# Start-up rework: weight loads split by head group, first LayerNorm and first two rotary sine products moved to the vector engine, causal-mask matmuls merged

A Trainium2 kernel in raw Bass, reviewed for correctness before it was run.

## The reference

~~~python
import numpy as np
import jax
import jax.numpy as jnp
def _softmax(x, axis=-1):
    return jax.nn.softmax(x, axis=axis)
def _gelu(x):
    return jax.nn.gelu(x, approximate=True)
def _silu(x):
    return jax.nn.silu(x)
def _sigmoid(x):
    return jax.nn.sigmoid(x)
def _layernorm(x, axis=-1, eps=1e-05):
    m = jnp.mean(x, axis=axis, keepdims=True)
    v = jnp.var(x, axis=axis, keepdims=True)
    return (x - m) / jnp.sqrt(v + eps)
def _scatter_add(tgt, idx, src, axis=0):
    return tgt.at[idx].add(src)
def _segment_sum(src, seg, n):
    return jax.ops.segment_sum(src, seg, n)
kernel_name = 'mk_seq_preln_d1_jaxref_r4_cd75f1'
def setup_inputs(seed: int=0):
    np.random.seed(seed)
    _w = jnp.asarray
    def _L0_attn_setup():
        import jax, jax.numpy as jnp
        import numpy as np
        B, N, H = (1, 1024, 512)
        NH, HD = (16, H // 16)
        WINDOW = 1024
        EPS = 1e-06
        THETA = 10000.0
        NEG = -1e+30
        def rmsnorm(x, w):
            var = jnp.mean(jnp.square(x.astype(jnp.float32)), axis=-1, keepdims=True)
            return (x * jax.lax.rsqrt(var + EPS)).astype(w.dtype) * w
        def rotate_half(x):
            x1, x2 = (x[..., :x.shape[-1] // 2], x[..., x.shape[-1] // 2:])
            return jnp.concatenate((-x2, x1), axis=-1)
        key = jax.random.key(seed)
        k1, k2, k3 = jax.random.split(key, 3)
        x = jax.random.normal(k1, (B, N, H), dtype=jnp.float32)
        w_qkv = jax.random.normal(k2, (H, 3 * H), dtype=jnp.float32) * (1.0 / np.sqrt(H))
        w_out = jax.random.normal(k3, (H, H), dtype=jnp.float32) * (1.0 / np.sqrt(H))
        q_gamma = jnp.ones((HD,), dtype=jnp.float32)
        k_gamma = jnp.ones((HD,), dtype=jnp.float32)
        return {'x': x, 'w_qkv': w_qkv, 'w_out': w_out, 'q_gamma': q_gamma, 'k_gamma': k_gamma}
    _L0_attn_in = _L0_attn_setup()
    def _L0_ffn_setup():
        import jax, jax.numpy as jnp
        import numpy as np
        BLOCK = 128
        MAXVAL = 448.0
        def _quant_dequant(x_flat):
            xb = x_flat.reshape(-1, BLOCK)
            s = jnp.max(jnp.abs(xb), axis=1, keepdims=True) / MAXVAL
            q = (xb / s).astype(jnp.float8_e4m3fn)
            return (q.astype(jnp.float32) * s).reshape(x_flat.shape)
        key = jax.random.key(seed)
        k1, k2 = jax.random.split(key)
        B, T, D, OUT = (4, 1024, 512, 512)
        x = jax.random.normal(k1, (B, T, D), dtype=jnp.float32)
        limit = float(np.sqrt(6.0 / (D + OUT)))
        weight = jax.random.uniform(k2, (OUT, D), minval=-limit, maxval=limit, dtype=jnp.float32)
        return {'x': x, 'weight': weight}
    _L0_ffn_in = _L0_ffn_setup()
    _d = {'L0_attn_x': _L0_attn_in['x'], 'L0_attn_w_qkv': _L0_attn_in['w_qkv'], 'L0_attn_w_out': _L0_attn_in['w_out'], 'L0_attn_q_gamma': _L0_attn_in['q_gamma'], 'L0_attn_k_gamma': _L0_attn_in['k_gamma'], 'L0_ffn_weight': _L0_ffn_in['weight']}
    _x0 = _d['L0_attn_x']
    _d['L0_attn_x'] = jax.random.normal(jax.random.fold_in(jax.random.key(seed), 1), (4, 512, 512), dtype=_x0.dtype)
    del _x0
    return _d
def reference(L0_attn_x, L0_attn_w_qkv, L0_attn_w_out, L0_attn_q_gamma, L0_attn_k_gamma, L0_ffn_weight):
    def _L0_attn_ref(x, w_qkv, w_out, q_gamma, k_gamma):
        import jax, jax.numpy as jnp
        import numpy as np
        B, N, H = (1, 1024, 512)
        NH, HD = (16, H // 16)
        WINDOW = 1024
        EPS = 1e-06
        THETA = 10000.0
        NEG = -1e+30
        def rmsnorm(x, w):
            var = jnp.mean(jnp.square(x.astype(jnp.float32)), axis=-1, keepdims=True)
            return (x * jax.lax.rsqrt(var + EPS)).astype(w.dtype) * w
        def rotate_half(x):
            x1, x2 = (x[..., :x.shape[-1] // 2], x[..., x.shape[-1] // 2:])
            return jnp.concatenate((-x2, x1), axis=-1)
        b, n, _ = x.shape
        qkv = jnp.einsum('bnh,hm->bnm', x, w_qkv)
        q, k, v = jnp.split(qkv, 3, axis=-1)
        q = q.reshape(b, n, NH, HD).transpose(0, 2, 1, 3)
        k = k.reshape(b, n, NH, HD).transpose(0, 2, 1, 3)
        v = v.reshape(b, n, NH, HD).transpose(0, 2, 1, 3)
        q = rmsnorm(q, q_gamma)
        k = rmsnorm(k, k_gamma)
        inv_freq = 1.0 / THETA ** (jnp.arange(0, HD, 2, dtype=jnp.float32) / HD)
        t = jnp.arange(n, dtype=jnp.float32)
        freqs = t[:, None] * inv_freq[None, :]
        emb = jnp.concatenate((freqs, freqs), axis=-1)
        cos = jnp.cos(emb)[None, None, :, :]
        sin = jnp.sin(emb)[None, None, :, :]
        q = q * cos + rotate_half(q) * sin
        k = k * cos + rotate_half(k) * sin
        kv_len = k.shape[-2]
        q_idx = jnp.arange(n)[:, None] + (kv_len - n)
        k_idx = jnp.arange(kv_len)[None, :]
        mask = (q_idx >= k_idx) & (q_idx - k_idx <= WINDOW)
        scores = jnp.einsum('bhqd,bhkd->bhqk', q, k) / np.sqrt(HD)
        scores = jnp.where(mask[None, None, :, :], scores, NEG)
        attn = jax.nn.softmax(scores, axis=-1)
        out = jnp.einsum('bhqk,bhkd->bhqd', attn, v)
        out = out.transpose(0, 2, 1, 3).reshape(b, n, H)
        return jnp.einsum('bnh,hm->bnm', out, w_out)
    def _L0_ffn_ref(x, weight):
        import jax, jax.numpy as jnp
        import numpy as np
        BLOCK = 128
        MAXVAL = 448.0
        def _quant_dequant(x_flat):
            xb = x_flat.reshape(-1, BLOCK)
            s = jnp.max(jnp.abs(xb), axis=1, keepdims=True) / MAXVAL
            q = (xb / s).astype(jnp.float8_e4m3fn)
            return (q.astype(jnp.float32) * s).reshape(x_flat.shape)
        B, T, D = x.shape
        x_deq = _quant_dequant(x.reshape(-1)).reshape(B * T, D)
        w_deq = _quant_dequant(weight.reshape(-1)).reshape(weight.shape)
        out = x_deq @ w_deq.T
        return out.reshape(B, T, -1)
    x = L0_attn_x
    x = x + _L0_attn_ref(_layernorm(x, axis=-1), L0_attn_w_qkv, L0_attn_w_out, L0_attn_q_gamma, L0_attn_k_gamma)
    x = x + _L0_ffn_ref(_layernorm(x, axis=-1), L0_ffn_weight)
    return x
_drawn_inputs = setup_inputs
def setup_inputs(seed=0):
    import zlib
    import numpy as np
    out = dict(_drawn_inputs(seed))
    spreads = {'L0_attn_q_gamma': (1.0, 0.2), 'L0_attn_k_gamma': (1.0, 0.551)}
    factors = {}
    for name, (base, spread) in spreads.items():
        noise = np.random.default_rng([zlib.crc32(name.encode()), seed]).standard_normal(out[name].shape)
        drawn = base * np.exp(spread * noise) if base else spread * noise
        out[name] = jnp.asarray(drawn.astype(out[name].dtype))
    for name, factor in factors.items():
        out[name] = (out[name] * factor).astype(out[name].dtype)
    return out
~~~

## The kernel before

This version passed the check below.

Parts that the change does not touch are left out, as marked.

~~~python
from contextlib import ExitStack
import numpy as np
import concourse.bass as bass
from concourse import mybir
ALU = mybir.AluOpType
ACT = mybir.ActivationFunctionType
AX = mybir.AxisListType
F32 = mybir.dt.float32
F32R = mybir.dt.float32r
BF16 = mybir.dt.bfloat16
I32 = mybir.dt.int32
P = 128
B, N, D = 4, 512, 512
HD = 32
HALF = HD // 2
HG = P // HD
G = D // P
TT = N // P
QKV_G = 3 * P
SPLIT_ROWS = 3 * HD
SHIFT_ROW = SPLIT_ROWS
LN_EPS = 1e-5
RMS_EPS = 1e-6
THETA = 10000.0
NEG = -1e30
# ... lines 26 to 28 left out
EXPONENT_BITS = 0x7F800000
SM_SCALE = 1.0 / float(np.sqrt(HD))
S_UNITS = ([(0, (0, 1, 2, 3))] + [(1, (0, 1)), (1, (2, 3))]
           + [(2, (j,)) for j in range(HG)] + [(3, (j,)) for j in range(HG)])
NS = len(S_UNITS)
ST_UNITS = ([[(j, 0, 0)] for j in range(HG)]
            + [[(j, 1, 0), (j, 3, N - P)] for j in range(HG)]
            + [[(j, 2, 0), (j + 1, 2, N // 2)] for j in (0, 2)])
NST = len(ST_UNITS)
STACKS = 6
QC = 8
QC_V = 6
OUT_AT = {(0, 3): 0, (0, 4): 1, (1, 0): 2, (1, 1): 3}
H_AT = ((), (), (0, 1), (2, 3), ())
Q8_AT = (0, 3)
FFN_AT = (1, 4)
SCORES_AT = (0, 1, 2, 4, 5, 6, 7, 9, 10, 11, 12)
MAX_AT = 14
# ... lines 47 to 55 left out
def build_program(nc, x, w_qkv, w_out, q_gamma, k_gamma, w_ffn, rope, out):
    with ExitStack() as ctx:
        def sb(name, shape, dt=F32):
            return ctx.enter_context(nc.sbuf_tensor(name, shape, dt))
        def ps(name, shape, dt=F32):
            return ctx.enter_context(nc.psum_tensor(name, shape, dt))
        def sem(name):
            return ctx.enter_context(nc.semaphore(name))
# ... lines 64 to 96 left out
        qkT_lo = sb("qkT_lo", [P, 2, N], F32R)
        q_stack = sb("q_stack", [P, 2, HG, N], F32R)
        k_stack = sb("k_stack", [P, 2, HG, N], F32R)
        bounce = nc.dram_tensor("bounce", (2, 2, 2, P, N), F32, kind="Internal").ap()
        rowmax = sb("rowmax", [P, 2, HG * TT])
        negmax = sb("negmax", [HG * TT, P], F32R)
        prob = sb("prob", [P, NST, N])
        den_r = sb("den_r", [P, N // HD])
# ... lines 105 to 115 left out
        rscl = sb("rscl", [P, G])
        y = sb("y", [P, D])
        mag = sb("mag", [P, D])
        q8 = sb("q8", [P, 2, D], BF16)
        q8T = sb("q8T", [P, G, P], F32R)
        gp = [ps(f"gp{i}", [P, 512]) for i in range(2)]
        sp_ = [ps(f"sp{i}", [P, 512]) for i in range(2)]
        tp = [ps(f"tp{i}", [P, 512]) for i in range(2)]
        pv = ps("pv", [P, 512])
        dn = ps("dn", [P, 512])
        slot = gp + sp_
        s_wload = [sem(f"w_loaded{i}") for i in range(G)]
        s_tload = sem("tables_loaded")
        s_const = sem("constants_ready")
        s_ident = sem("identity_ready")
        s_pool_c = sem("constants_step")
        s_const_v = sem("vector_constants_ready")
        s_fold = sem("tables_folded")
        s_whi = sem("wqkv_hi_ready")
        s_wlo = sem("wqkv_lo_ready")
        s_wout_ld = sem("wout_loaded")
        s_wout_hi = sem("wout_hi_ready")
        s_wout_lo = sem("wout_lo_ready")
        s_wffn_ld = sem("wffn_loaded")
        s_wq = sem("wffn_quant_step")
# ... lines 141 to 146 left out
        s_var = sem("ln_var_eps")
        s_rs = sem("ln_rstd")
        s_nm = sem("ln_shift")
        s_h = sem("h_ready")
        s_hT = sem("h_transposed")
        s_hT_hi = sem("hT_hi_ready")
# ... lines 153 to 156 left out
        s_sq = sem("squares_ready")
        s_ss = sem("square_sums")
        s_ssv = sem("mean_squares")
        s_rrs = sem("head_rstd")
# ... lines 161 to 195 left out
        s_bounce = [sem(f"bounce_written{i}") for i in range(2)]
        wq_stage = [prob[:, 3 * i:3 * i + 3, :].rearrange("p a n -> p (a n)") for i in range(3)]
        wq_stage.append(x1[:, 0:3, :].rearrange("p a n -> p (a n)"))
        wffn_stage = [x1[:, 3, :], prob[:, 9, :], att[:], v[:, 3].rearrange("p t n -> p (t n)")]
        def of_groups(w, lo, hi):
            return w.rearrange("p (c n) -> p c n", c=3)[:, :, lo * P:hi * P]
        W_PARTS = ((0, 1), (1, 2), (2, G))
        def f(ap):
            return ap.bitcast(F32)
        def quant_bufs(t, tail=False):
            if tail and t >= 2:
                return prob[:, 2 * t, :], prob[:, 2 * t + 1, :]
            return (xh[:, 2, :], xh[:, 3, :]) if t % 2 else (y[:], mag[:])
        def summed(n):
            return n + 1
        def batches(eng, body):
            body(0, True, False)
            with eng.Fori(1, B - 1) as b:
                body(b, False, False)
            body(B - 1, False, True)
        block = ctx.enter_context(nc.Block())
        @block.sync
        def _(q):
            x_t = x.rearrange("b (t p) d -> b p t d", p=P)
            out_t = out.rearrange("b (t p) d -> b t p d", p=P)
            def stack(s, hg):
                for i, (src, ready) in enumerate(((qkT_hi, s_qk_hi), (qkT_lo, s_qk_lo))):
                    q.wait_ge(ready, 2 * (s + 1))
                    q.dma_start(bounce[hg % 2, i].rearrange("c p n -> p c n"), f(src[:])).then_inc(s_bounce[i], 16)
                for r, i in ((0, 0), (1, 0), (2, 0), (2, 1), (1, 1), (0, 1)):
                    part = int((r, i) in ((2, 0), (1, 1)))
                    q.wait_ge(s_bounce[part], 16 * (s + 1))
                    q.dma_start(f((q_stack, k_stack)[i][r * HD:(r + 1) * HD, hg % 2, :, :]),
                                bounce[hg % 2, part, i].rearrange("(j p) n -> p j n", p=HD)).then_inc(s_stack, 16)
            def store(p, tiles):
                for t in tiles:
                    q.wait_ge(s_acc, summed(G * (4 * p + t + 1)))
                    q.dma_start(out_t[bass.ds(p, 1), t].rearrange("o p d -> p (o d)"),
                                x1[:, t, :]).then_inc(s_out, 16)
            q.dma_start(xh[:], x_t[0]).then_inc(s_x, 16)
            for i in range(G):
                q.dma_start(wq_stage[i], w_qkv[i * P:(i + 1) * P, :]).then_inc(s_wload[i], 16)
            q.dma_start(table, rope).then_inc(s_tload, 16)
            q.dma_start(gamma[:, 0, :], q_gamma.rearrange("(o n) -> o n", o=1).to_broadcast([P, HD])).then_inc(s_tload, 16)
            q.dma_start(gamma[:, 1, :], k_gamma.rearrange("(o n) -> o n", o=1).to_broadcast([P, HD])).then_inc(s_tload, 16)
            for t in range(TT):
                q.dma_start(wffn_stage[t], w_ffn[t * P:(t + 1) * P, :]).then_inc(s_wffn_ld, 16)
            stack(0, 0)
            def body(b, first, last):
                for hg in range(G):
                    s = 4 * b + hg
                    if not (last and hg == 3):
                        stack(s + 1, (hg + 1) % G)
                    if first and hg == 0:
# ... lines 250 to 262 left out
        def _(pe):
            def split_product(dst, a_hi, a_lo, w_hi, w_lo, n):
                for i in range(n):
                    pe.matmul(dst, a_hi(i), w_hi(i), start=(i == 0), stop=False)
                    pe.matmul(dst, a_hi(i), w_lo(i), start=False, stop=False)
                    mm = pe.matmul(dst, a_lo(i), w_hi(i), start=False, stop=(i == n - 1))
                return mm
            def banks_free(s):
                pe.wait_ge(s_mneg, s + 1)
                pe.wait_ge(s_raw, min(TT * (s + 3), TT * G * B) if isinstance(s, int) else TT * (s + 3))
            def step_start(b, hg, first, last):
# ... lines 274 to 276 left out
                if first and hg == 0:
                    pe.wait_ge(s_wffn_lo, G - 1)
                    pe.wait_ge(s_wlo, G * len(W_PARTS))
                    return
                banks_free(s - 1)
# ... lines 282 to 291 left out
            def transpose_h(b, t):
                pe.wait_ge(s_h, TT * b + t + 1)
                if isinstance(b, int) and b == 0:
                    pass
# ... lines 296 to 300 left out
                for g in range(G):
                    mm = pe.transpose(slot[t][:, g * P:(g + 1) * P], xh[:, t, g * P:(g + 1) * P], ident[:])
                mm.then_inc(s_hT, 1)
            def project(s, hg, t, blocks=range(G)):
# ... lines 305 to 310 left out
                for i in blocks:
                    pe.matmul(dst, a_hi[:, i, :], w_hi[:, i], start=(i == 0), stop=False)
                    pe.matmul(dst, a_hi[:, i, :], w_lo[:, i], start=False, stop=False)
                    mm = pe.matmul(dst, a_lo[:, i, :], w_hi[:, i], start=False, stop=(i == G - 1))
                if blocks[-1] == G - 1:
                    mm.then_inc(s_qkv, 1)
# ... lines 317 to 321 left out
                    for t in range(TT):
                        mm = pe.transpose(tp[i][:, t * P:(t + 1) * P], rot[:, t, i * P:(i + 1) * P], ident[:])
                    mm.then_inc(s_qkT, 1)
            def scores(s, hg, u):
                t, heads = S_UNITS[u]
                if u == 0:
                    pe.wait_ge(s_stack, 16 * STACKS * (s + 1))
                if not (isinstance(s, int) and s == 0 and u < 2):
                    pe.wait_ge(s_max, NS * s + u - 1)
                bank = sp_[(NS * hg + u) % 2]
                q_st, k_st = q_stack[0:SPLIT_ROWS, hg % 2], k_stack[0:SPLIT_ROWS, hg % 2]
                width = (t + 1) * P
                for i in range(len(heads)):
                    pe.matmul(bank[:, i * width + t * P:(i + 1) * width], ident_bf[:], mask_q[:], start=(i == 0), stop=False,
                              skip_group_check=True)
                for i, j in enumerate(heads):
                    lo = i * width
                    mm = pe.matmul(bank[:, lo:lo + width], q_st[:, j, t * P:(t + 1) * P],
                                   k_st[:, j, 0:width], start=False, stop=True,
                                   skip_group_check=True)
                mm.then_inc(s_S, 1)
            def transpose_max(s, hg):
                pe.wait_ge(s_max, NS * (s + 1))
                pe.transpose(sp_[0][0:HG * TT, 0:P], rowmax[:, hg % 2, :], ident[:]).then_inc(s_mT, 1)
            def t_scores(s, hg, v, more1):
                if v == 0:
                    pe.wait_ge(s_m, 16 * (s + 1))
                if v < 2 and more1:
                    pe.wait_ge(s_qk_lo, 2 * (s + 1) + v + 1)
                else:
                    pe.wait_ge(s_exp, NST * s + v - 1)
                bank = tp[v % 2]
                q_st, k_st = q_stack[0:SHIFT_ROW + 1, hg % 2], k_stack[0:SHIFT_ROW + 1, hg % 2]
                for i, (j, kt, lo) in enumerate(ST_UNITS[v]):
                    pe.matmul(bank[:, lo:lo + P], ident_bf[:], mask_k[:], start=(i == 0), stop=False,
                              skip_group_check=True)
                for j, kt, lo in ST_UNITS[v]:
                    width = N - kt * P
                    mm = pe.matmul(bank[:, lo:lo + width], k_st[:, j, kt * P:(kt + 1) * P],
                                   q_st[:, j, kt * P:N], start=False, stop=True,
                                   skip_group_check=True)
                mm.then_inc(s_T, 1)
            def attend(s, hg, units, need, first_chunk, last_chunk, sums=(False, True)):
                pe.wait_ge(s_exp, NST * s + need)
                if first_chunk and not (isinstance(s, int) and s == 0):
                    pe.wait_ge(s_att, s)
                by_kt = {}
                for u in units:
                    for j, kt, lo in ST_UNITS[u]:
                        by_kt.setdefault(kt, []).append((u, j, lo))
                for sum_only in sums:
                    dst = dn if sum_only else pv
                    for n, (kt, parts) in enumerate(by_kt.items()):
                        for u, j, lo in parts:
                            c = slice(j * HD, (j + 1) * HD)
                            lhs = ones[:] if sum_only else v[:, hg, kt, j * HD:(j + 1) * HD]
                            mm = pe.matmul(dst[c, kt * P:N], lhs, prob[:, u, lo:lo + N - kt * P],
                                           start=(kt == 0), stop=(last_chunk and n == len(by_kt) - 1),
                                           skip_group_check=True)
                if True in sums:
                    mm.then_inc(s_pv, 1)
            def out_proj(p, t, s):
# ... lines 384 to 403 left out
            def ffn(p, t):
                n = TT * p + t
                pe.wait_ge(s_qTc, n + 1)
                for g in range(G):
# ... lines 408 to 412 left out
                    pe.matmul(bank[:], q8T[:, g, :], wffn_hi[:, g, :], start=True, stop=False)
                    pe.matmul(bank[:], q8T[:, g, :], wffn_lo[:, g, :], start=False, stop=True).then_inc(s_ff, 1)
            def transpose_wffn(t):
                pe.wait_ge(s_wq, (QC + 1) * (t + 1))
# ... lines 417 to 498 left out
        def _(act):
# ... lines 500 to 505 left out
            def copy_qkv(s, hg, t):
# ... lines 507 to 509 left out
                if t == 0 and not (isinstance(s, int) and s < 4):
                    act.wait_ge(s_pv, 3 * (s - 3))
                act.copy(qk[:, t, :], gp[t % 2][:, 0:2 * P]).then_inc(s_qk, 1)
                act.copy(v[:, hg, t, :], gp[t % 2][:, 2 * P:3 * P]).then_inc(s_raw, 1)
            def square(s):
                act.wait_ge(s_qk, TT * (s + 1))
                if isinstance(s, int) and s == 0:
                    act.wait_ge(s_fold, 6)
                act.activation(tmp[:], qk[:], ACT.Square).then_inc(s_sq, 1)
            def qk_hi(s):
                for i in range(2):
                    act.wait_ge(s_qkT, 2 * s + i + 1)
                    if i == 0 and not (isinstance(s, int) and s == 0):
                        act.wait_ge(s_bounce[0], 16 * s)
                    act.copy(qkT_hi[:, i, :], tp[i][:]).then_inc(s_qk_hi, 1)
            def exp(s, v):
                act.wait_ge(s_T, NST * s + v + 1)
                if not (isinstance(s, int) and s == 0) and v in (0, 4, 8):
                    act.wait_ge(s_pv, 3 * (s - 1) + v // 4 + 1)
                act.activation(prob[:, v, :], tp[v % 2][:], ACT.Exp, scale=SM_SCALE).then_inc(s_exp, 1)
            def att_hi(s, hg):
                act.wait_ge(s_att, s + 1)
                act.copy(attT_hi[:, hg, :], att[:]).then_inc(s_att_hi, 1)
            def ln_apply(b):
                act.wait_ge(s_nm, b + 1)
                for t in range(TT):
                    act.activation(xh[:, t, :], xh[:, t, :], ACT.Identity, bias=ln_nm[:, t:t + 1],
                                   scale=ln_rs[:, t:t + 1]).then_inc(s_h, 1)
            def ffn_ln_apply(p, t, tail=False):
                act.wait_ge(s_fnm, p + 1)
                dst, _ = quant_bufs(t, tail)
                if tail and t == 2:
                    act.wait_ge(s_pv, 3 * G * B)
                act.activation(dst, x1[:, t, :], ACT.Identity, bias=f_nm[:, t:t + 1],
                               scale=f_rs[:, t:t + 1]).then_inc(s_h2, 1)
            def wffn_split_hi(t):
                act.wait_ge(s_wq_T, t + 1)
# ... lines 547 to 560 left out
            def body(b, first, last):
                for hg in range(G):
                    s = 4 * b + hg
                    more2 = not (last and hg >= 2)
                    if hg == 0 and not last:
                        act.wait_ge(s_hT, TT * (b + 1))
                        act.dma_start(xh[:], x_t[bass.ds(b + 1, 1)].rearrange("o p t d -> p (o t) d")).then_inc(s_x, 16)
                    if hg >= 2 and not first:
                        ffn_ln_apply(b - 1, 2 * (hg - 2))
# ... lines 570 to 579 left out
                    if not (first and hg == 0):
                        act.wait_ge(s_m, 16 * s)
                    act.mul(negmax[:], sp_[0][0:HG * TT, 0:P], -1.0).then_inc(s_mneg, 1)
                    act.wait_ge(s_mneg, s + 1)
                    act.dma_start(f(q_stack[SHIFT_ROW:SHIFT_ROW + 1, hg % 2, :, :]), f(negmax[:])).then_inc(s_m, 16)
# ... lines 585 to 592 left out
                            att_hi(s - 1, (hg - 1) % G)
                    if hg == 0 and not last:
                        ln_apply(b + 1)
                    if first and hg == 1:
                        act.wait_ge(s_wout_ld, 16)
                        act.copy(wout_hi[:], x1[:]).then_inc(s_wout_hi, 1)
                    if hg > 0:
                        if hg == 1 and not first:
                            act.wait_ge(s_op, TT * b)
                        att_hi(s - 1, (hg - 1) % G)
            def split_hi(lo, hi, i):
                act.copy(of_groups(wqkv_hi[:, i, :], lo, hi), of_groups(wq_stage[i], lo, hi)).then_inc(s_whi, 1)
            ln_apply(0)
            for i in range(G):
                act.wait_ge(s_wload[i], 16)
                split_hi(*W_PARTS[0], i)
                h_hi(0, i)
            for part in (1, 2):
                for i in range(G):
                    split_hi(*W_PARTS[part], i)
            for t in range(TT):
                copy_qkv(0, 0, t)
            square(0)
            for t in range(TT):
                copy_qkv(1, 1, t)
            qk_hi(0)
            square(1)
            for t in range(TT - 1):
                wffn_split_hi(t)
            act.wait_ge(s_wlo, G * len(W_PARTS))
            batches(act, body)
            att_hi(G * B - 1, 3)
            for t in range(TT):
                ffn_ln_apply(B - 1, t, True)
            for t in range(TT):
                q8_copy(B - 1, t)
        @block.vector
        def _(dve):
            def ln_stats(b):
                dve.wait_ge(s_x, 16 * (b + 1))
                for t in range(TT):
                    dve.bn_stats(ln_st[:, t, :], xh[:, t, :]).then_inc(s_st, 1)
                dve.wait_ge(s_st, TT * (b + 1))
                dve.tensor_copy(wait_v[:], ones[:, 0:1])
                for t in range(TT):
                    dve.bn_aggr(ln_mv[:, t, :], ln_st[:, t, :]).then_inc(s_mv, 1)
                dve.wait_ge(s_mv, TT * (b + 1))
                dve.tensor_scalar(ln_var[:], ln_mv[:, :, 1], LN_EPS, None, ALU.add).then_inc(s_var, 1)
            def ln_shift(b):
                dve.wait_ge(s_rs, b + 1)
                dve.scalar_tensor_tensor(out=ln_nm[:], in0=ln_mv[:, :, 0], scalar=-1.0, in1=ln_rs[:],
                                         op0=ALU.mult, op1=ALU.mult).then_inc(s_nm, 1)
            def h_lo(b, tiles):
                for t in tiles:
                    dve.wait_ge(s_hT_hi, TT * b + t + 1)
                    dve.tensor_tensor(hT_lo[:, t, :, :].rearrange("p g n -> p (g n)"), slot[t][:],
                                      f(hT_hi[:, t, :, :]).rearrange("p g n -> p (g n)"),
                                      ALU.subtract).then_inc(s_hT_lo, 1)
            def square_sums(s):
                dve.wait_ge(s_sq, s + 1)
                dve.tensor_reduce(ss[:], tmp[:].rearrange("p t (h n) -> p (t h) n", n=HD), AX.X, ALU.add).then_inc(s_ss, 1)
                dve.wait_ge(s_ss, s + 1)
                dve.tensor_scalar(ssv[:], ss[:], 1.0 / HD, RMS_EPS, ALU.mult, ALU.add).then_inc(s_ssv, 1)
            def rotated(s):
                dve.wait_ge(s_sin, 4 * (s + 1))
                dve.wait_ge(s_cos, 2 * (s + 1))
                dve.tensor_tensor(rot[:], rot[:], tmp[:], ALU.add).then_inc(s_rsum, 1)
            def qk_lo(s):
                for i in range(2):
                    dve.wait_ge(s_qk_hi, 2 * s + i + 1)
                    if i == 0 and not (isinstance(s, int) and s == 0):
                        dve.wait_ge(s_bounce[1], 16 * s)
                    dve.tensor_tensor(qkT_lo[:, i, :], tp[i][:], f(qkT_hi[:, i, :]), ALU.subtract).then_inc(s_qk_lo, 1)
            def row_max(s, hg, u):
                if u == 0 and not (isinstance(s, int) and s < 2):
# ... lines 668 to 672 left out
                src = sp_[(NS * hg + u) % 2][:, 0:w * len(heads)].rearrange("p (j n) -> p j n", n=w)
                dve.tensor_reduce(m[:, heads[0]:heads[-1] + 1, t], src, AX.X, ALU.max).then_inc(s_max, 1)
            def normalise(s, k):
                if k == 0:
# ... lines 677 to 683 left out
                elif k == 2:
                    dve.wait_ge(s_dr, s + 1)
                    dve.transpose(att[:], den_r[:].unsqueeze(2).to_broadcast([P, N // HD, HD])).then_inc(s_db, 1)
                else:
                    dve.wait_ge(s_db, s + 1)
                    dve.tensor_tensor(att[:], pv[:], att[:], ALU.mult).then_inc(s_att, 1)
            def quantise(k, src, scale, done, at, y=y[:], mag=mag[:]):
                blk = src.rearrange("p (g n) -> p g n", g=G)
                if k > 0:
                    dve.wait_ge(done, at + k)
                if k == 0:
                    i = dve.tensor_reduce(amax[:], blk, AX.X, ALU.max, apply_absolute_value=True)
# ... lines 696 to 704 left out
                else:
                    i = dve.tensor_scalar(mag, mag, FP8_MIN_NORMAL, ROUND_4BIT, ALU.max, ALU.mult)
                i.then_inc(done, 1)
            def ffn_moments(p):
                dve.wait_ge(s_fst, 9 * p + TT)
# ... lines 710 to 714 left out
            def ffn_shift(p):
                dve.wait_ge(s_frs, p + 1)
                dve.scalar_tensor_tensor(out=f_nm[:], in0=f_mv[:, :, 0], scalar=-1.0, in1=f_rs[:],
                                         op0=ALU.mult, op1=ALU.mult).then_inc(s_fnm, 1)
            def ffn_quant(p, t, k, tail=False):
                if k == 0:
                    dve.wait_ge(s_h2, TT * p + t + 1)
                val, step = quant_bufs(t, tail)
                quantise(k, val, scl[:, t, :], s_q[t], QC * p, val, step)
            def ffn_sum(p, t):
                n = TT * p + t
                for g in range(G):
# ... lines 727 to 730 left out
                    dve.scalar_tensor_tensor(out=a, in0=slot[ffn_bank(t, g)][:], scalar=scl[:, t, g:g + 1],
                                             in1=a, op0=ALU.mult, op1=ALU.add).then_inc(s_acc, 1)
            def out_sum(p, t):
                if t == 0:
# ... lines 735 to 740 left out
            def wffn_quant(t):
# ... lines 742 to 748 left out
                dve.wait_ge(s_wq, at + QC_V + 1)
                dve.tensor_tensor(y[:], y[:], mag[:], ALU.subtract).then_inc(s_wq, 1)
                dve.wait_ge(s_wq, at + QC)
                dve.tensor_tensor(wffn_stage[t].rearrange("p (g n) -> p g n", g=G), y[:].rearrange("p (g n) -> p g n", g=G),
                                  scl[:, 0, :].unsqueeze(2).to_broadcast([P, G, P]), ALU.mult).then_inc(s_wq, 1)
                dve.wait_ge(s_wq, at + QC + 1)
            def wffn_split(t):
                dve.wait_ge(s_wffn_hi, t + 1)
                cols = slice(t * P, (t + 1) * P)
                dve.tensor_tensor(wffn_lo[:, :, cols], slot[t][:].rearrange("p (g n) -> p g n", g=G),
                                  f(wffn_hi[:, :, cols]), ALU.subtract).then_inc(s_wffn_lo, 1)
            def body(b, first, last):
                for hg in range(G):
# ... lines 762 to 787 left out
                    if hg == 0 and not last:
                        ln_shift(b + 1)
                    if quant:
                        ffn_sum(b - 1, quant[0])
                    if more2:
                        rotated(s + 2)
                    if hg == 0 and not first:
                        for t in (0, 1):
                            out_sum(b - 1, t)
                            ffn_stats(b - 1, t)
                    if first and hg == 2:
                        dve.wait_ge(s_wout_hi, 1)
                        dve.tensor_tensor(wout_lo[:], x1[:], f(wout_hi[:]), ALU.subtract).then_inc(s_wout_lo, 1)
                    if hg == 1:
                        if not first:
                            for t in (2, 3):
                                out_sum(b - 1, t)
                                ffn_stats(b - 1, t)
                            ffn_moments(b - 1)
                        if not last:
                            h_lo(b + 1, range(TT))
                    if quant:
                        ffn_sum(b - 1, quant[1])
            dve.memset(ones[:], 1.0).then_inc(s_const_v, 1)
            dve.wait_ge(s_const_v, 1)
            dve.memset(wait_v[:], 0.0).then_inc(s_acc, 1)
            for i in range(2):
                dve.memset(q8[:, i, 0:2], 0.0).then_inc(s_qT, 1)
            ln_stats(0)
            ln_shift(0)
            h_lo(0, range(TT))
            def split_lo(part):
                lo, hi = W_PARTS[part]
                for i in range(G):
                    dve.wait_ge(s_whi, G * part + i + 1)
                    dve.tensor_tensor(of_groups(wqkv_lo[:, i, :], lo, hi), of_groups(wq_stage[i], lo, hi),
                                      f(of_groups(wqkv_hi[:, i, :], lo, hi)), ALU.subtract).then_inc(s_wlo, 1)
            split_lo(0)
            split_lo(1)
            dve.wait_ge(s_tload, 48)
            for i in range(2):
                dve.tensor_tensor(rope_c[:, i], table[:, 0], gamma[:, i, :].unsqueeze(1).to_broadcast([P, TT, HD]),
                                  ALU.mult).then_inc(s_fold, 1)
                for h in range(2):
                    dve.tensor_tensor(rope_s[:, i, :, h * HALF:(h + 1) * HALF], table[:, 1, :, h * HALF:(h + 1) * HALF],
                                      gamma[:, i, (1 - h) * HALF:(2 - h) * HALF].unsqueeze(1).to_broadcast([P, TT, HALF]),
                                      ALU.mult).then_inc(s_fold, 1)
            dve.wait_ge(s_fold, 6)
            split_lo(2)
            wffn_quant(0)
            square_sums(0)
            rotated(0)
            wffn_quant(1)
            qk_lo(0)
            square_sums(1)
            wffn_quant(2)
            rotated(1)
            for t in range(TT - 1):
                wffn_split(t)
            batches(dve, body)
            for k in range(4):
                normalise(G * B - 1, k)
            p = B - 1
            for t in range(TT):
                out_sum(p, t)
                ffn_stats(p, t)
            ffn_moments(p)
            ffn_shift(p)
            for t in range(TT):
                for k in range(QC_V):
                    ffn_quant(p, t, k, True)
            for t in range(TT):
                ffn_sum(p, t)
        @block.gpsimd
        def _(pool):
            def power(dst, src, done):
                pool.tensor_tensor(dst, src, half_neg[:, 0:src.shape[-1]], ALU.pow).then_inc(done, 1)
            def cos_part(s):
                raw = qk[:].rearrange("p t (i j n) -> p t i j n", i=2, j=HG)
                r = rot[:].rearrange("p t (i j n) -> p t i j n", i=2, j=HG)
                pool.wait_ge(s_qk, TT * (s + 1))
                if not (isinstance(s, int) and s == 0):
                    pool.wait_ge(s_qkT, 2 * s)
                for i in range(2):
                    cos = rope_c[:, i, :, :].unsqueeze(2).to_broadcast([P, TT, HG, HD])
                    pool.tensor_tensor(r[:, :, i], raw[:, :, i], cos, ALU.mult).then_inc(s_cos, 1)
            def sin_part(s):
                raw = qk[:].rearrange("p t (i j n) -> p t i j n", i=2, j=HG)
                t4 = tmp[:].rearrange("p t (i j n) -> p t i j n", i=2, j=HG)
                pool.wait_ge(s_ss, s + 1)
                for i in range(2):
                    for h in range(2):
                        src = raw[:, :, i, :, (1 - h) * HALF:(2 - h) * HALF]
                        sin = rope_s[:, i, :, h * HALF:(h + 1) * HALF].unsqueeze(2).to_broadcast([P, TT, HG, HALF])
                        pool.tensor_tensor(t4[:, :, i, :, h * HALF:(h + 1) * HALF], src, sin, ALU.mult).then_inc(s_sin, 1)
            def head_norm(s):
                pool.wait_ge(s_ssv, s + 1)
                if not (isinstance(s, int) and s == 0):
                    pool.wait_ge(s_rope, s)
                power(rs[:], ssv[:], s_rrs)
                pool.wait_ge(s_rsum, s + 1)
                pool.wait_ge(s_rrs, s + 1)
                r = rot[:].rearrange("p t (h n) -> p (t h) n", n=HD)
                pool.tensor_tensor(r, r, rs[:].unsqueeze(2).to_broadcast([P, 2 * HG * TT, HD]), ALU.mult).then_inc(s_rope, 1)
            def round_fp8(p, t, tail=False):
                val, step = quant_bufs(t, tail)
                q, at = s_q[t], QC * p + QC_V
                pool.wait_ge(q, at)
                pool.tensor_tensor(val, val, step, ALU.add).then_inc(q, 1)
                pool.wait_ge(q, at + 1)
                pool.wait_ge(s_qT, TT * p + t + 1)
                pool.tensor_tensor(q8[:, t % 2, :], val, step, ALU.subtract).then_inc(q, 1)
            def att_lo(s, hg):
                pool.wait_ge(s_att_hi, s + 1)
                pool.tensor_tensor(attT_lo[:, hg, :], att[:], f(attT_hi[:, hg, :]), ALU.subtract).then_inc(s_att_lo, 1)
            def ln_power(b):
                pool.wait_ge(s_var, b + 1)
                power(ln_rs[:], ln_var[:], s_rs)
            def ffn_power(p):
                pool.wait_ge(s_fst, 9 * (p + 1))
                power(f_rs[:], f_var[:], s_frs)
            def body(b, first, last):
                for hg in range(G):
                    s = 4 * b + hg
                    if hg == 0 and not last:
                        ln_power(b + 1)
                    if hg == 2 and not first:
                        ffn_power(b - 1)
                    t = 2 * (hg - 2)
                    if hg >= 2 and not first:
                        round_fp8(b - 1, t)
                    if not (last and hg >= 2):
                        cos_part(s + 2)
                    if hg == 0 and not first:
                        att_lo(s - 1, (hg - 1) % G)
                    if not (last and hg >= 2):
                        sin_part(s + 2)
                    if hg >= 2 and not first:
                        round_fp8(b - 1, t + 1)
                    if not (last and hg >= 2):
                        head_norm(s + 2)
                    if hg > 0:
                        att_lo(s - 1, (hg - 1) % G)
            def step(ins, count=[0]):
                count[0] += 1
                ins.then_inc(s_pool_c, 1)
                pool.wait_ge(s_pool_c, count[0])
            step(pool.memset(half_neg[:], -0.5))
            step(pool.memset(ident[:], 0.0))
            pool.affine_select(ident[:], ident[:], pattern=[[-1, P]], compare_op=ALU.not_equal, fill=1.0,
                               base=0, channel_multiplier=1).then_inc(s_ident, 1)
            ln_power(0)
            pool.wait_ge(s_ident, 1)
            step(pool.tensor_copy(ident_bf[:], ident[:]))
            step(pool.memset(mask_q[:], 0.0))
            step(pool.affine_select(mask_q[:], mask_q[:], pattern=[[-1, P]], compare_op=ALU.is_ge, fill=NEG,
                                    base=0, channel_multiplier=1))
            step(pool.memset(mask_k[:], 0.0))
            step(pool.memset(f(k_stack[SHIFT_ROW:SHIFT_ROW + HD, :, :, :]), 1.0))
            pool.affine_select(mask_k[:], mask_k[:], pattern=[[1, P]], compare_op=ALU.is_ge, fill=NEG,
                               base=0, channel_multiplier=-1).then_inc(s_const, 1)
            pool.wait_ge(s_fold, 6)
            for g in range(2):
                cos_part(g)
                sin_part(g)
                head_norm(g)
            batches(pool, body)
            att_lo(G * B - 1, 3)
            ffn_power(B - 1)
            for t in range(TT):
                round_fp8(B - 1, t, True)
_NAMES = ["L0_attn_x", "L0_attn_w_qkv", "L0_attn_w_out", "L0_attn_q_gamma", "L0_attn_k_gamma", "L0_ffn_weight"]
def kernel(**inputs):
    import numpy as _np
    import concourse.bacc as _bacc
    from concourse import mybir as _mybir
    from concourse.bass_utils import run_bass_kernel_spmd as _run
    nc = _bacc.Bacc("TRN2", target_bir_lowering=False, num_devices=1, dynamic_dma_scratch_size=512)
    arrays = {f"in_{n}": _np.ascontiguousarray(inputs[n]) for n in _NAMES}
    arrays["in_rope"] = rope_tables()
    args = [nc.dram_tensor(n, a.shape, _mybir.dt.from_np(a.dtype), kind="ExternalInput").ap() for n, a in arrays.items()]
    args.append(nc.dram_tensor("out_0", (B, N, D), _mybir.dt.float32, kind="ExternalOutput").ap())
# ... lines 970 to 973 left out
~~~

## The change

The change shortens the serial start of the kernel. The columns of `w_qkv` for the first head group arrive in their own DMAs, so the high/low split and the first projection can begin before the rest has landed. The vector engine normalises the first batch directly as (x − mean)·rstd and also computes the sine half of rotary for steps 0 and 1, which relieves ScalarE and GpSimd. In both score routines the per-head mask matmuls become one matmul with a broadcast mask and a strided PSUM output.

~~~diff
--- before.py
+++ after.py
@@ -124,8 +124,9 @@
         pv = ps("pv", [P, 512])
         dn = ps("dn", [P, 512])
         slot = gp + sp_
         s_wload = [sem(f"w_loaded{i}") for i in range(G)]
+        s_wrest = sem("w_rest_loaded")
         s_tload = sem("tables_loaded")
         s_const = sem("constants_ready")
         s_ident = sem("identity_ready")
         s_pool_c = sem("constants_step")
@@ -212,8 +213,17 @@
             body(0, True, False)
             with eng.Fori(1, B - 1) as b:
                 body(b, False, False)
             body(B - 1, False, True)
+        def sin_part(eng, s):
+            raw = qk[:].rearrange("p t (i j n) -> p t i j n", i=2, j=HG)
+            t4 = tmp[:].rearrange("p t (i j n) -> p t i j n", i=2, j=HG)
+            eng.wait_ge(s_ss, s + 1)
+            for i in range(2):
+                for h in range(2):
+                    src = raw[:, :, i, :, (1 - h) * HALF:(2 - h) * HALF]
+                    sin = rope_s[:, i, :, h * HALF:(h + 1) * HALF].unsqueeze(2).to_broadcast([P, TT, HG, HALF])
+                    eng.tensor_tensor(t4[:, :, i, :, h * HALF:(h + 1) * HALF], src, sin, ALU.mult).then_inc(s_sin, 1)
         block = ctx.enter_context(nc.Block())
         @block.sync
         def _(q):
             x_t = x.rearrange("b (t p) d -> b p t d", p=P)
@@ -232,10 +242,11 @@
                     q.wait_ge(s_acc, summed(G * (4 * p + t + 1)))
                     q.dma_start(out_t[bass.ds(p, 1), t].rearrange("o p d -> p (o d)"),
                                 x1[:, t, :]).then_inc(s_out, 16)
             q.dma_start(xh[:], x_t[0]).then_inc(s_x, 16)
-            for i in range(G):
-                q.dma_start(wq_stage[i], w_qkv[i * P:(i + 1) * P, :]).then_inc(s_wload[i], 16)
+            for lo, hi, done in ((0, 1, s_wload), (1, G, [s_wrest] * G)):
+                for i in range(G):
+                    q.dma_start(of_groups(wq_stage[i], lo, hi), of_groups(w_qkv[i * P:(i + 1) * P, :], lo, hi)).then_inc(done[i], 16)
             q.dma_start(table, rope).then_inc(s_tload, 16)
             q.dma_start(gamma[:, 0, :], q_gamma.rearrange("(o n) -> o n", o=1).to_broadcast([P, HD])).then_inc(s_tload, 16)
             q.dma_start(gamma[:, 1, :], k_gamma.rearrange("(o n) -> o n", o=1).to_broadcast([P, HD])).then_inc(s_tload, 16)
             for t in range(TT):
@@ -330,11 +341,12 @@
                     pe.wait_ge(s_max, NS * s + u - 1)
                 bank = sp_[(NS * hg + u) % 2]
                 q_st, k_st = q_stack[0:SPLIT_ROWS, hg % 2], k_stack[0:SPLIT_ROWS, hg % 2]
                 width = (t + 1) * P
-                for i in range(len(heads)):
-                    pe.matmul(bank[:, i * width + t * P:(i + 1) * width], ident_bf[:], mask_q[:], start=(i == 0), stop=False,
-                              skip_group_check=True)
+                n = len(heads)
+                pe.matmul(bank[:, 0:n * width].rearrange("p (j n) -> p j n", n=width)[:, :, t * P:width],
+                          ident_bf[:], mask_q[:].unsqueeze(1).to_broadcast([P, n, P]), start=True, stop=False,
+                          skip_group_check=True)
                 for i, j in enumerate(heads):
                     lo = i * width
                     mm = pe.matmul(bank[:, lo:lo + width], q_st[:, j, t * P:(t + 1) * P],
                                    k_st[:, j, 0:width], start=False, stop=True,
@@ -351,11 +363,12 @@
                 else:
                     pe.wait_ge(s_exp, NST * s + v - 1)
                 bank = tp[v % 2]
                 q_st, k_st = q_stack[0:SHIFT_ROW + 1, hg % 2], k_stack[0:SHIFT_ROW + 1, hg % 2]
-                for i, (j, kt, lo) in enumerate(ST_UNITS[v]):
-                    pe.matmul(bank[:, lo:lo + P], ident_bf[:], mask_k[:], start=(i == 0), stop=False,
-                              skip_group_check=True)
+                n, step = len(ST_UNITS[v]), max(1, ST_UNITS[v][-1][2] // P)
+                pe.matmul(bank[:].rearrange("p (a n) -> p a n", n=P)[:, 0:(n - 1) * step + 1:step, :],
+                          ident_bf[:], mask_k[:].unsqueeze(1).to_broadcast([P, n, P]), start=True, stop=False,
+                          skip_group_check=True)
                 for j, kt, lo in ST_UNITS[v]:
                     width = N - kt * P
                     mm = pe.matmul(bank[:, lo:lo + width], k_st[:, j, kt * P:(kt + 1) * P],
                                    q_st[:, j, kt * P:N], start=False, stop=True,
@@ -530,9 +543,9 @@
             def att_hi(s, hg):
                 act.wait_ge(s_att, s + 1)
                 act.copy(attT_hi[:, hg, :], att[:]).then_inc(s_att_hi, 1)
             def ln_apply(b):
-                act.wait_ge(s_nm, b + 1)
+                act.wait_ge(s_nm, b)
                 for t in range(TT):
                     act.activation(xh[:, t, :], xh[:, t, :], ACT.Identity, bias=ln_nm[:, t:t + 1],
                                    scale=ln_rs[:, t:t + 1]).then_inc(s_h, 1)
             def ffn_ln_apply(p, t, tail=False):
@@ -601,13 +614,14 @@
                             act.wait_ge(s_op, TT * b)
                         att_hi(s - 1, (hg - 1) % G)
             def split_hi(lo, hi, i):
                 act.copy(of_groups(wqkv_hi[:, i, :], lo, hi), of_groups(wq_stage[i], lo, hi)).then_inc(s_whi, 1)
-            ln_apply(0)
             for i in range(G):
                 act.wait_ge(s_wload[i], 16)
                 split_hi(*W_PARTS[0], i)
+            for i in range(G):
                 h_hi(0, i)
+            act.wait_ge(s_wrest, 16 * G)
             for part in (1, 2):
                 for i in range(G):
                     split_hi(*W_PARTS[part], i)
             for t in range(TT):
@@ -813,9 +827,12 @@
             dve.memset(wait_v[:], 0.0).then_inc(s_acc, 1)
             for i in range(2):
                 dve.memset(q8[:, i, 0:2], 0.0).then_inc(s_qT, 1)
             ln_stats(0)
-            ln_shift(0)
+            dve.wait_ge(s_rs, 1)
+            for t in range(TT):
+                dve.tensor_scalar(xh[:, t, :], xh[:, t, :], ln_mv[:, t, 0:1], ln_rs[:, t:t + 1],
+                                  ALU.subtract, ALU.mult).then_inc(s_h, 1)
             h_lo(0, range(TT))
             def split_lo(part):
                 lo, hi = W_PARTS[part]
                 for i in range(G):
@@ -835,14 +852,16 @@
             dve.wait_ge(s_fold, 6)
             split_lo(2)
             wffn_quant(0)
             square_sums(0)
+            sin_part(dve, 0)
             rotated(0)
             wffn_quant(1)
             qk_lo(0)
             square_sums(1)
+            sin_part(dve, 1)
+            rotated(1)
             wffn_quant(2)
-            rotated(1)
             for t in range(TT - 1):
                 wffn_split(t)
             batches(dve, body)
             for k in range(4):
@@ -870,17 +889,8 @@
                     pool.wait_ge(s_qkT, 2 * s)
                 for i in range(2):
                     cos = rope_c[:, i, :, :].unsqueeze(2).to_broadcast([P, TT, HG, HD])
                     pool.tensor_tensor(r[:, :, i], raw[:, :, i], cos, ALU.mult).then_inc(s_cos, 1)
-            def sin_part(s):
-                raw = qk[:].rearrange("p t (i j n) -> p t i j n", i=2, j=HG)
-                t4 = tmp[:].rearrange("p t (i j n) -> p t i j n", i=2, j=HG)
-                pool.wait_ge(s_ss, s + 1)
-                for i in range(2):
-                    for h in range(2):
-                        src = raw[:, :, i, :, (1 - h) * HALF:(2 - h) * HALF]
-                        sin = rope_s[:, i, :, h * HALF:(h + 1) * HALF].unsqueeze(2).to_broadcast([P, TT, HG, HALF])
-                        pool.tensor_tensor(t4[:, :, i, :, h * HALF:(h + 1) * HALF], src, sin, ALU.mult).then_inc(s_sin, 1)
             def head_norm(s):
                 pool.wait_ge(s_ssv, s + 1)
                 if not (isinstance(s, int) and s == 0):
                     pool.wait_ge(s_rope, s)
@@ -920,9 +930,9 @@
                         cos_part(s + 2)
                     if hg == 0 and not first:
                         att_lo(s - 1, (hg - 1) % G)
                     if not (last and hg >= 2):
-                        sin_part(s + 2)
+                        sin_part(pool, s + 2)
                     if hg >= 2 and not first:
                         round_fp8(b - 1, t + 1)
                     if not (last and hg >= 2):
                         head_norm(s + 2)
@@ -948,9 +958,8 @@
                                base=0, channel_multiplier=-1).then_inc(s_const, 1)
             pool.wait_ge(s_fold, 6)
             for g in range(2):
                 cos_part(g)
-                sin_part(g)
                 head_norm(g)
             batches(pool, body)
             att_lo(G * B - 1, 3)
             ffn_power(B - 1)
~~~

## The check

The check is the build for the chip, then a run in the instruction-level simulator with its race detector on. The run must end, and the outputs must be finite and agree with the reference within bounds. The ways it can end:

A. it passes
B. a data race: two accesses to the same memory (SBUF, PSUM or DRAM) that nothing orders, a PSUM bank conflict among them
C. a semaphore race: a wait that different increments can meet, or an increment or clear that is not ordered with a wait and can change what the wait sees
D. deadlock or hang: instructions wait on each other for ever, whether the build finds the cycle, the simulator stops, or the run times out
E. NaN or inf turns up in an output or on the way
F. wrong values: finite, but they differ from the reference by more than the check allows
G. a read of memory that was never written or still holds another tile's data, or an access out of bounds
H. the build refuses the kernel: no space, an operand or instruction that the hardware rules do not allow, or a check of the builder such as low-precision accumulation
I. the chip stops the program with an error

## The review, before the run

**First LayerNorm.**
- `ln_stats(0)` waits for `s_mv`, and `dve.wait_ge(s_rs, 1)` covers `ln_rs`. `ALU.subtract, ALU.mult` gives (x − mean)·rstd, in place with equal addresses.
- `s_h` now has two producers: DVE supplies 1..4 and ACT the rest. ACT's `ln_apply(1)` needs `s_nm` ≥ 1, which needs `s_rs` ≥ 2, `s_var` ≥ 2, `s_x` ≥ 32 and then ACT's `s_hT` ≥ 4. PE has therefore passed its first four `s_h` waits before ACT adds any.
- That same chain protects `ln_rs` and `xh` from early overwrite.
- `ln_shift(0)` is gone, so `s_nm` counts 1, 2, 3 for batches 1, 2, 3. `act.wait_ge(s_nm, b)` matches on every trip.

**Weight loads.**
- Part 0 uses `s_wload[i]` at 16 each. The rest adds 4×16 = 64 to `s_wrest`, and ACT waits for the full `16 * G`.
- DVE reads the staging only after `s_whi`, so it inherits both waits.
- `of_groups` gives the same [128, 3, cols] shape on both sides. Columns 0:128 and 128:512 cover each section.
- Moving `h_hi` after all four part-0 splits leaves the `s_whi` order unchanged and makes no cycle. PE's `s_hT` needs only DVE, Pool and the x load.

**Mask matmuls.**
- `S_UNITS` gives n·width of 512, 512, 384 and 512. The slice `t*P:width` hits each head's diagonal block.
- `ST_UNITS` gives steps 1, 3 and 2, so blocks {0}, {0,3} and {0,2}. These equal the old `lo` values 0, 384 and 256.
- Output is at most 512 columns in one bank. A single `start=True` clears the bank's bits and sets those of all mask blocks. The score matmuls then add on the diagonal and overwrite elsewhere, as the Trainium skill's PSUM page describes.
- The stride-0 moving operand and stepped slice are the only build risks.

**Sine on DVE.**
- `qk` is ordered through `s_sq`, since `square` waits for `s_qk`. `rope_s` is covered by `s_fold` 6, and `tmp` is free after `s_ss`.
- `rotated` waits for `s_sin` 4 then 8, and for `s_cos` 2 then 4. Pool's first sine is step 2, behind `s_ss` ≥ 3, which DVE issues after it has passed `s_sin` ≥ 8. The two producers cannot be confused.
- `square(1)` rewrites `tmp` only after `qk_hi(0)`. That waits for `s_qkT`, hence for Pool's `head_norm(0)` and so for `s_rsum` ≥ 1.
- The access patterns have three free dimensions, the same as on Pool.

**DVE reordering.** `rotated(1)` now precedes `wffn_quant(2)`. It needs `cos_part(1)`, which needs `s_qk` 8 and `s_qkT` 2. `square_sums(1)` already required both, through `qk_hi(0)` and `square(1)`, so there is no new cycle.

**Least trusted place.** `copy_qkv(1, 1, t)` overwrites `qk` while `cos_part(0)` on Pool and `sin_part(dve, 0)` may still read it. The guard is in left-out lines.
- A guard on `s_rsum` or `s_rope` covers both readers, because `rotated` waits for both counters.
- A guard on `s_sin` alone used to cover cosine through Pool program order, since cosine ran before sine on one engine. It would no longer do so, and nothing visible would order `cos_part(0)` against the ACT copy.
- `qk_hi(0)` comes after those copies and does not help.
- `rotated` waits for the two counters separately, which suggests waits written per producer rather than by Pool order. A guard on the rotated sum is the more natural reading.

Numerics change only by rounding in batch 0. One extra semaphore should fit.

Chances: A 64, B 21, C 4, D 3, E 1, F 2, G 1, H 4, I 0.

Forecast: A

## The result

The version passed the check.

## Which parts matter

Each of these was run through the same check:

- the change without its part at lines 236 to 336 (from `for i in range(G):`) of the kernel before: deadlocked ("DeadlockException: Deadlock detected! / simulate(): machine quiescent with 62 timeline(s) still parked — deadlock: /   core 0 I-3366: parked on SemWait { wait: SyncWait { sync_type: semaphore, id: 104, ant_name: Some("w_rest_loaded"), wait_mode: sem_ge_imm, wait_value: Some(64), wait_reg: None }, receive_overhead_ns: 8 }")
- the change without its part at lines 355 to 605 (from `for i, (j, kt, lo) in enumerate(ST_UNITS[v]):`) of the kernel before: deadlocked ("DeadlockException: Deadlock detected! / simulate(): machine quiescent with 29 timeline(s) still parked — deadlock: /   core 0 I-3366: parked on SemWait { wait: SyncWait { sync_type: semaphore, id: 126, ant_name: Some("ln_shift"), wait_mode: sem_ge_imm, wait_value: Some(1), wait_reg: None }, receive_overhead_ns: 8 }")

## Why

The version passed. Two of the new pairings are also decided by runs with a part left out. The rest follows from reading the code and from the full pass.

**The rest of the weights.**
- SP issues eight loads. Four go to `s_wload[i]` at 16 each and four to `s_wrest`, which ends at 64. No SP wait stands in front of them.
- ACT passes `act.wait_ge(s_wrest, 16 * G)` only at the full total. The Trainium skill's page "DMA: Bandwidth & Descriptors" warns that loads sharing one semaphore can fill an intermediate count for each other. The full total leaves no such gap.
- With the part at lines 236 to 336 left out, the old loop loads everything on `s_wload` and nothing raises `s_wrest`. That run deadlocked on "w_rest_loaded" at wait_value 64. This is a wait with no producer.

**The first LayerNorm.**
- `ln_shift(0)` is gone from DVE, so three changes must go together: no `ln_apply(0)` on ACT, `act.wait_ge(s_nm, b)`, and four `s_h` increments from DVE.
- The three remaining `ln_shift` calls raise `s_nm` to 1, 2 and 3. `ln_apply(1)` to `ln_apply(3)` wait for exactly those values.
- With the part at lines 355 to 605 left out, the old `ln_apply` and its call for batch 0 return. That run deadlocked on "ln_shift" at wait_value 1.
- In code order, ACT's `ln_apply(0)` stands before its `h_hi(0, i)` calls. DVE's `h_lo(0, range(TT))` waits for `s_hT_hi`, and DVE's first `ln_shift` comes later, in `body`. So ACT waits for a DVE line behind `h_lo`, and `h_lo` waits for ACT. That `h_hi` raises `s_hT_hi` is inferred, because its body is left out.
- Restoring only `b + 1` would make `ln_apply(1)` wait for 2 with only 1 available (not run).

**Two producers of one counter.**
- On `s_h`, DVE gives 1 to 4. ACT adds more only after `act.wait_ge(s_hT, TT * (b + 1))`, when PE has consumed those four.
- On `s_sin`, DVE gives 1 to 8. Pool starts with step 2 behind `s_ss` ≥ 3, which DVE raises only after it has passed `rotated(1)`.

**The sines on DVE.**
- `tmp` is rewritten after `eng.wait_ge(s_ss, s + 1)`.
- `rotated` still waits for `s_sin` and `s_cos` separately, so it holds although the products now come from two engines. Dropping the `s_sin` wait because producer and reader share DVE would leave that read unordered (not run).

**The merged masks.**
- `S_UNITS` gives n·width of 512, 512, 384 and 512, with the slice `t*P:width` on each head's diagonal.
- `ST_UNITS` gives steps 1, 3 and 2, so blocks {0}, {0, 3} and {0, 2}, the old `lo` values.
- One `start=True` precedes all score matmuls, which use `start=False`. A step of 1 for the pairs would put the second mask in block 1 (not run).

**Not settled.**
- Each part left out also reverted one of the mask merges, and the deadlocks say nothing about those.
- The DVE sines and the earlier `rotated(1)` were not run alone.
- The guard before `copy_qkv(1, 1, t)` overwrites `qk` is in left-out lines. The pass means the race detector reported nothing there, but not which wait orders it.

## On a chip

How much start-up time the change saves is not shown by any run here. By the Trainium skill's page "SBUF — State Buffer", a VectorE op with two SBUF inputs contends with a GpSimd op that reads SBUF, so the DVE sines and Pool's cosines may hold each other up on a chip. That would cost time and not values.

## The review in hindsight

The forecast was right. What decided it was counting each new wait against its producers: `s_nm` at 1, 2, 3 for batches 1 to 3, and `s_wrest` at 4×16 = 64. The two runs with a part left out stopped at just these pairs.

The largest doubt, 21 for a data race with the overwrite of `qk` as the least trusted place, rested on lines that are left out. The `qk` question was put as a choice between a guard on the rotated sum and one that leaned on Pool's program order. The pass fits the first, but does not show which wait is there. No real flaw appears in the visible steps. The weights' path could have been closed more firmly by noting that SP has no wait in front of the split loads.

## What to carry to other kernels

When the first trip of a repeated stage moves to another engine, recount every semaphore that the old producer raised, and adjust the waits that counted on it in the same change; before a wait is removed, check which memory accesses it also ordered. When a load is split and gains a new semaphore, check that the producer and the wait arrive together and that loads sharing it are awaited at their full total. Where two engines now raise one counter, show that different increments cannot meet one wait on it, for example because the second engine cannot start before the first one's values are consumed.
